# A change to a kernel

A Trainium2 kernel in raw Bass. Each change is traced through the code before it is run; then its result is given, and at the end why.

## The inputs

From the reference program:

~~~python
kernel_name = 'mk_early_fusion_d1_tok_img1024_r4_e8c935'
~~~

The reference program's inputs, by name, type and shape:

~~~text
x: float32 [32, 3, 64, 64]
txt: float32 [32, 32, 256]
L0_tok_ln1_w: float32 [768]
L0_tok_W: float32 [256, 768]
L0_tok_ln2_w: float32 [256]
L0_attn_Wq: float32 [256, 256]
L0_attn_bq: float32 [256]
L0_attn_Wk: float32 [256, 256]
L0_attn_bk: float32 [256]
L0_attn_Wv: float32 [256, 256]
L0_attn_bv: float32 [256]
L0_attn_Wo: float32 [256, 256]
L0_attn_bo: float32 [256]
L0_attn_Wks: float32 [256]
L0_attn_bks: float32 []
L0_ffn_shared_w1: float32 [256, 1024]
L0_ffn_shared_b1: float32 [1024]
L0_ffn_shared_w2: float32 [1024, 256]
L0_ffn_shared_b2: float32 [256]
L0_ffn_router_w: float32 [256, 8]
L0_ffn_router_b: float32 [8]
L0_ffn_exp_w1: float32 [8, 256, 1024]
L0_ffn_exp_b1: float32 [8, 1024]
L0_ffn_exp_w2: float32 [8, 1024, 256]
L0_ffn_exp_b2: float32 [8, 256]
~~~

## The kernel

This version passes the check below. Parts that the changes do not touch are left out, as marked.

~~~python
from contextlib import ExitStack
import numpy as np
import concourse.bass as bass
# ... lines 4 to 9 stand in the diff
ACT = mybir.ActivationFunctionType
AX = mybir.AxisListType
P = 128
IMAGES, CHANNELS, SIDE, PATCH = 32, 3, 64, 16
GRID = SIDE // PATCH
IMG_TOK = GRID * GRID
TXT_TOK = 32
SEQ = IMG_TOK + TXT_TOK
D = 256
KD = D // P
PD = CHANNELS * PATCH * PATCH
KP = PD // P
HEADS, HS = 16, 16
FF = 1024
KF = FF // P
EXPERTS, TOP = 8, 2
EPS = 1e-5
TOKENS = IMAGES * SEQ
TILES = TOKENS // P
ROUNDS = 4
R_IMG = IMAGES // ROUNDS
R_TOK = R_IMG * SEQ
R_TILES = R_TOK // P
# ... lines 33 to 44 stand in the diff
    copy(dst, src)
PRIMED = 1
def prime(engine, *sems):
    for s in sems:
        engine.sem_inc(s, PRIMED)
class Chain:
    def __init__(self, engine, sem):
        self.engine, self.sem, self.n, self.base = engine, sem, 0, 0
    def ends(self, ins):
        ins.then_inc(self.sem, 1)
        self.n += 1
        return self
    def settled(self):
        self.engine.wait_ge(self.sem, self.base + self.n)
# ... lines 59 to 61 left out
    def loop(self, i, first, per_round):
        self.base, self.n = first + i * per_round, 0
    def leave(self, first, per_round, rounds):
        assert self.n == per_round, (self.n, per_round)
        self.base, self.n = 0, first + per_round * rounds
def program(nc, a, out, stop=None, dbg=None):
    ctx = ExitStack()
    with ctx:
        def sb(name, shape, dt=F32):
            return ctx.enter_context(nc.sbuf_tensor(name, shape, dt))
        def sem(name):
# ... lines 73 to 80 stand in the diff
        parity = sb("parity", [P, 4])
        pos = sb("pos", [P, D])
        tri = sb("tri", [P, P], BF16)
        ones = sb("ones", [P, P], BF16)
        small = sb("small", [P, 64])
        vcols = sb("vcols", [P, 12])
        ln2_w = sb("ln2_w", [P, D])
        bo = sb("bo", [P, D])
# ... lines 89 to 103 stand in the diff
        v = sb("v", [P, R_IMG, P])
        lg = sb("lg", [2 * SEQ, 2, 8, SEQ])
        pr = sb("pr", [2 * SEQ, 2, 8, KPAD])
# ... lines 107 to 112 left out
        xf_s = sb("xf_s", [P, R_TILES, D])
        xf_t = sb("xf_t", [P, R_TILES, KD, P])
# ... lines 115 to 118 left out
        half = sb("half", [P, 4])
        pad = sb("pad", [1, 16])
# ... lines 121 to 129 left out
        gate = sb("gate", [P, TILES, TOP])
# ... lines 131 to 133 left out
        n_til = sb("n_til", [P, EXPERTS])
        one8 = sb("one8", [P, EXPERTS])
        end = sb("end", [P, EXPERTS])
        base = sb("base", [P, EXPERTS])
        where = sb("where", [P, TILES, EXPERTS])
        wsel = sb("wsel", [P, TILES, EXPERTS])
        slot_f = sb("slot_f", [P, TOP, TILES])
# ... lines 141 to 177 stand in the diff
            i, n = divmod(j, R_TILES)
            if n == 0:
                return dst[R_IMG * i:R_IMG * (i + 1), 0:IMG_TOK, :]
            b = R_IMG * i + 4 * (n - 1)
            return dst[b:b + 4, IMG_TOK:SEQ, :]
        @block.sync
# ... lines 184 to 190 stand in the diff
            for i in range(ROUNDS):
                sp.dma_start(h[:, R_TILES * i + 1:R_TILES * i + 3, :],
                             a["txt"].rearrange("b s d -> (b s) d")[2 * P * i:2 * P * (i + 1)]
# ... lines 194 to 203 stand in the diff
                return
# ... lines 205 to 266 stand in the diff
            pool.wait_ge(S["pool"], 2)
            inverse_root(4, 1)
# ... lines 269 to 280 stand in the diff
                        pool.wait_ge(S["pr_tr"], PRIMED + UNITS * i + u - 1)
                    else:
                        pool.wait_ge(S["pr_tr"], PRIMED + UNITS * i)
                    b = u % 2
                    g.tensor_tensor(pr[:, b, :, 0:SEQ], lg[:, b],
# ... lines 286 to 299 stand in the diff
            for j in range(TILES):
# ... lines 301 to 325 stand in the diff
            prime(act, S["pt_put"], S["xf_put"])
            for dst, src in ((ident, a["c_ident"]), (vcols, a["vcols"]), (small, a["c_small"]),
                             (parity, a["c_parity"]), (pos, a["c_pos"]), (attn_bias, a["c_bias"]),
                             (ln2_w, a["ln2_w"].partition_broadcast(P)), (bo, a["bo"].partition_broadcast(P)),
# ... lines 330 to 337 stand in the diff
            with act.Fori(0, ROUNDS) as i:
                def xn_tile(n):
                    act.wait_ge(S["xn_tr"], R_TILES * i + n + 1)
                    src = ps[:, 4 + n, 0:KD * P].rearrange("p (k c) -> p k c", k=KD)
                    for k in range(KD):
                        dst = xn_t[:, k, 0:R_TOK].rearrange("p (b t) -> p b t", t=SEQ)
# ... lines 344 to 362 left out
                def put(u):
# ... lines 364 to 368 left out
                    s.copy(p_t[:, u % 2, :], ps[0:KPAD + SEQ, 6 + u % 2, 0:8 * SEQ]).then_inc(S["pt_put"], 1)
# ... lines 370 to 378 left out
                act.wait_ge(S["rt_lg"], PRIMED + i + 1)
                s.activation(g_exp[:], g_lg[:], ACT.Exp).then_inc(S["rt_exp"], 1)
            if stop == "attn":
# ... lines 382 to 391 stand in the diff
                    if n == 0:
                        act.wait_ge(S["h_tr"], 2 * t)
                    s.activation(hg[:, 512 * n:512 * (n + 1)], hp[:, 512 * n:512 * (n + 1)], ACT.Gelu)\
                        .then_inc(S["gelu"], 1)
            def gelu0():
                for n in range(2):
                    act.wait_ge(S["hp_ready"], n + 1)
                    s.activation(hg[:, 512 * n:512 * (n + 1)], hp[:, 512 * n:512 * (n + 1)], ACT.Gelu)\
                        .then_inc(S["gelu"], 1)
# ... lines 401 to 412 left out
        def _(dve):
# ... lines 414 to 416 left out
            spare = (pad[0:1, 0:1], half[0:1, 0:1], e.tensor_copy)
            dve.wait_ge(S["px_loaded"], 16 * ROUNDS)
            for i in range(ROUNDS):
                for c in range(2):
                    ch.ends(e.bn_stats(bn[:, 2 * i + c, :], px[:, i, PD // 2 * c:PD // 2 * (c + 1)]))
            ch.settled()
            for i in range(ROUNDS):
                ch.ends(e.bn_aggr(mv[:, i, :], bn[:, 2 * i:2 * i + 2, :]))
# ... lines 425 to 431 stand in the diff
                    .then_inc(S["w_put"], 1)
            dve.wait_ge(S["rstd_ready"], 1)
            for i in range(ROUNDS):
                e.tensor_scalar(pn[:, i, :], px[:, i, :], mv[:, i, 0:1], rstd[:, i:i + 1], ALU.subtract, ALU.mult)\
# ... lines 436 to 447 left out
            e.tensor_scalar(ve[:], mv[:, :, 1], EPS, None, ALU.add).then_inc(S["ve_ready"], 1)
# ... lines 449 to 456 left out
            for i in range(ROUNDS):
                ch.ends(e.tensor_tensor(h[:, R_TILES * i, :], h[:, R_TILES * i, :], pos[:], ALU.add))
            ch.settled()
            e.memset(ones[:], 1.0).then_inc(S["tok_done"], 1)
# ... lines 461 to 466 stand in the diff
            def norm(i, k, dst, signal):
                ch.settled_alone(spare)
                for n in range(R_TILES):
                    ch.ends(e.bn_stats(bn[:, n, :], tile_of(h, R_TILES * i + n)))
# ... lines 471 to 474 left out
                e.tensor_scalar(ve[:, 0:R_TILES], mv[:, 0:R_TILES, 1], EPS, None, ALU.add).then_inc(S["ve_ready"], 1)
                dve.wait_ge(S["rstd_ready"], k)
                for n in range(R_TILES):
                    e.tensor_scalar(dst(n), tile_of(h, R_TILES * i + n), mv[:, n, 0:1], rstd[:, n:n + 1],
                                    ALU.subtract, ALU.mult).then_inc(S[signal], 1)
            per = 2 * 2 * R_TILES + 2 * UNITS + KD * 2 + R_TILES + 16
            with dve.Fori(0, ROUNDS) as i:
                ch.loop(i, first, per)
                norm(i, 2 * i + 3, lambda n: xn[:, n, :], "xn_ready")
                for k in range(KD):
                    dve.wait_ge(S["proj"], 4 * i + k + 1)
                    for par in range(2):
                        e.tensor_scalar(qx[:, k, :, par, :],
                                        ps[:, k, 0:R_TOK].rearrange("p (b q) -> p b q", q=SEQ), vcols[:, 6 + k:7 + k],
                                        parity[:, 2 + par:3 + par], ALU.add, ALU.mult).then_inc(S["proj_put"], 1)
                def shift(u):
# ... lines 491 to 502 left out
                    e.tensor_tensor(lg[:, b], lg[:, b], mx[:, b].unsqueeze(2).broadcast_to([2 * SEQ, 8, SEQ]),
                                    ALU.subtract).then_inc(S["shifted"], 1)
# ... lines 505 to 510 left out
                def select(g):
                    dve.wait_ge(S["av"], PRIMED + UNITS * i + 4 * g + 4)
                    for k in range(KD):
# ... lines 514 to 519 left out
                        for dst, at_q, n_q in (
                                (o_t[:, k, 0, 4 * IMG_TOK * g:4 * IMG_TOK * (g + 1)], 0, IMG_TOK),
                                (o_t[:, k, 1 + g, :], IMG_TOK, TXT_TOK)):
                            e.scalar_tensor_tensor(
                                dst.rearrange("p (b q) -> p b q", b=4), o2[:, :, 0, at_q:at_q + n_q], parity[:, 0:1],
                                odd[:, :, at_q:at_q + n_q], ALU.mult, ALU.add).then_inc(S["o_put"], 1)
# ... lines 526 to 530 left out
                        select(0)
                denominators(UNITS - 1)
                select(1)
# ... lines 534 to 540 stand in the diff
                    ch.ends(ins)
                    ch.settled()
                R8 = [P, R_TILES, EXPERTS]
# ... lines 544 to 565 left out
                for c in range(TOP):
                    e.tensor_tensor(pick[:, c, bass.ds(R_TILES * i, R_TILES), :],
                                    small[:, 43:43 + EXPERTS].unsqueeze(1).broadcast_to(R8),
                                    g_idf[:, :, c:c + 1].broadcast_to(R8), ALU.is_equal).then_inc(S["cnt_ready"], 1)
                ch.settled()
                dve.wait_ge(S["cnt_ready"], TOP * (i + 1))
# ... lines 572 to 574 left out
            dve.wait_ge(S["cnt_ready"], TOP * ROUNDS)
            e.tensor_tensor(cnt[:], pick[:, 0], pick[:, 1], ALU.add).then_inc(S["cnt_ready"], 1)
            dve.wait_ge(S["rank_mm"], 1)
            ch.ends(e.tensor_copy(n_e[:], ps[:, 7, 0:EXPERTS]))
            ch.settled()
            ch.ends(e.tensor_tensor(n_cmp[:], n_e[:].unsqueeze(2).broadcast_to([P, EXPERTS, TILES]),
                                    small[:, 0:TILES].unsqueeze(1).broadcast_to([P, EXPERTS, TILES]), ALU.is_gt))
# ... lines 582 to 592 stand in the diff
            ch.settled()
            for c in range(TOP):
                ch.ends(e.tensor_tensor(wsel[:], where[:], pick[:, c], ALU.mult))
                ch.settled()
                ch.ends(e.reduce_sum(slot_f[:, c], wsel[:], AX.X))
                ch.settled()
            e.tensor_copy(slot_i[:], slot_f[:]).then_inc(S["slots_ready"], 1)
            ch.ends(e.tensor_tensor(
# ... lines 601 to 627 stand in the diff
                    dve.wait_ge(S["l1"], 2 * t + n + 1)
# ... lines 629 to 669 stand in the diff
            prime(pe, S["av"], S["pr_tr"])
            pe.wait_ge(S["c_loaded"], 16 * C_LOADS)
            pe.wait_ge(S["pn_ready"], ROUNDS)
            for k in range(KP):
                if k >= 2:
                    pe.wait_ge(S["pn_put"], k - 1)
                for i in range(ROUNDS):
                    last = t_.transpose(ps[:, 7 if k % 2 == 0 else 0, P * i:P * (i + 1)],
                                        pn[:, i, P * k:P * (k + 1)], ident[:])
                last.then_inc(S["pn_tr"], 1)
            pe.wait_ge(S["w_put"], KP)
            pe.wait_ge(S["pn_put"], KP)
            for i in range(ROUNDS):
                for k in range(KP):
                    last = t_.matmul(ps[:, 1 + i, 0:D], pn_t[:, k, i, :], tw_t[:, k, :], start=k == 0, stop=k == KP - 1)
                last.then_inc(S["tok_mm"], 1)
            if stop == "tok":
                return
            pe.wait_ge(S["tok_done"], 1)
            with pe.Fori(0, ROUNDS) as i:
                pe.wait_ge(S["o_put"], PRIMED + 8 * i)
                pe.wait_ge(S["xf_put"], PRIMED + R_TILES * i)
                for n in range(R_TILES):
                    pe.wait_ge(S["xn_ready"], R_TILES * i + n + 1)
                    for k in range(KD):
                        last = t_.transpose(ps[:, 4 + n, P * k:P * (k + 1)], xn[:, n, P * k:P * (k + 1)], ident[:])
                    last.then_inc(S["xn_tr"], 1)
                pe.wait_ge(S["xn_put"], KD * R_TILES * (i + 1))
                pe.wait_ge(S["rt_lg"], PRIMED + i)
                pe.wait_ge(S["xf_ready"], PRIMED + R_TILES * i)
                for n in range(4):
                    w, r = divmod(n, 2)
                    for k in range(KD):
                        last = t_.matmul(ps[:, n, 0:R_TOK], w_t[:, w, k, P * r:P * (r + 1)], xn_t[:, k, 0:R_TOK],
                                         start=k == 0, stop=k == KD - 1)
                    last.then_inc(S["proj"], 1)
                pe.wait_ge(S["pt_put"], PRIMED + UNITS * i)
                for n in range(2):
                    for b in range(4):
                        for r in range(KD):
                            for k in range(KD):
                                at_b = SEQ * (4 * n + b)
                                last = t_.matmul(ps[KPAD * r:KPAD * (r + 1), 6 + n, P * b:P * (b + 1)],
                                                 xn_t[:, k, at_b:at_b + KPAD], w_t[:, 2, k, P * r:P * (r + 1)],
                                                 start=k == 0, stop=k == KD - 1)
                    last.then_inc(S["v_mm"], 1)
                def scores(u):
# ... lines 717 to 722 left out
                    for b in range(4):
                        for k in range(KD):
                            c = SEQ * (4 * g + b)
                            last = t_.matmul(ps[0:2 * SEQ, r, SEQ * (2 * b + k):SEQ * (2 * b + k + 1)],
# ... lines 727 to 729 left out
                def transpose_probs(u):
# ... lines 731 to 742 left out
                    last.then_inc(S["pr_tr"], 1)
                def attend(u):
                    g, r = divmod(u, 4)
                    for b in range(4):
                        for k in range(KD):
                            last = t_.matmul(ps[32 * r:32 * (r + 1), 4 + k, 2 * SEQ * b:2 * SEQ * (b + 1)],
# ... lines 749 to 751 left out
                    last.then_inc(S["av"], 1)
# ... lines 753 to 765 left out
                for n in range(R_TILES):
                    for k in range(KD):
                        last = t_.matmul(ps[:, n, 0:D], o_t[:, k, n, :], w_t[:, 3, k, :], start=k == 0, stop=k == KD - 1)
                    last.then_inc(S["wo_mm"], 1)
                for n in range(R_TILES):
                    pe.wait_ge(S["xf_ready"], PRIMED + R_TILES * i + n + 1)
                    for k in range(KD):
                        last = t_.transpose(ps[:, 4 + n, P * k:P * (k + 1)],
                                            xf_s[:, n, P * k:P * (k + 1)], ident[:])
                    last.then_inc(S["xf_tr"], 1)
                for n in range(R_TILES):
                    pe.wait_ge(S["xf_put"], PRIMED + R_TILES * i + n + 1)
                    for k in range(KD):
                        last = t_.matmul(ps[:, 3, 8 * n:8 * n + 8], xf_t[:, n, k, :], rw[:, k, :],
                                         start=k == 0, stop=k == KD - 1)
                last.then_inc(S["rt_mm"], 1)
            if stop == "attn":
                return
            pe.wait_ge(S["cnt_ready"], TOP * ROUNDS + 1)
            pe.wait_ge(S["ones_set"], 3)
            last = t_.matmul(ps[:, 6, 0:TILES * EXPERTS], tri[:], cnt[:].rearrange("p t e -> p (t e)"),
                             start=True, stop=False)
            for j in range(TILES - 1):
                last = t_.matmul(ps[:, 6, EXPERTS * (j + 1):EXPERTS * TILES].rearrange("p (t e) -> p t e", e=EXPERTS),
                                 ones[:], cnt[:, j:j + 1, :].broadcast_to([P, TILES - 1 - j, EXPERTS]),
                                 start=False, stop=j == TILES - 2)
            for j in range(TILES):
                last = t_.matmul(ps[:, 7, 0:EXPERTS], ones[:], cnt[:, j, :], start=j == 0, stop=j == TILES - 1)
            last.then_inc(S["rank_mm"], 1)
            pe.wait_ge(S["slots_ready"], 2)
            def x_transpose(t, first=False):
                pe.wait_ge(S["xs_loaded"], 16 * (t + 1))
                if not first:
                    pe.wait_ge(S["x_put"], t)
                for k in range(KD):
                    last = t_.transpose(ps[:, 5, P * k:P * (k + 1)], xs[:, P * k:P * (k + 1)], ident[:])
# ... lines 802 to 820 stand in the diff
                    pe.wait_ge(S["gelu"], 2 * t + n + 1)
                    for k in range(4):
                        c = P * (4 * n + k)
# ... lines 824 to 838 stand in the diff
            layer1(1)
            x_transpose(2)
# ... lines 841 to 857 left out
def constants():
# ... lines 859 to 862 left out
    odd = ((np.arange(P) // HS) % 2).astype(f)
    parity = np.stack([1 - odd, odd, (1 - odd) * f(HS ** -0.5), odd * f(HS ** -0.5)], 1).astype(f)
    small = np.zeros((P, 64), f)
# ... lines 866 to 872 stand in the diff
    ya, xa = yy.reshape(-1)[:, None] * omega, xx.reshape(-1)[:, None] * omega
    pe = np.concatenate([np.sin(xa), np.cos(xa), np.sin(ya), np.cos(ya)], 1).astype(f)
    return {"c_ident": np.eye(P, dtype=f), "c_bias": np.tile(bias, (2, 1)), "c_parity": parity, "c_small": small,
            "c_pos": np.tile(pe, (P // IMG_TOK, 1)),
# ... lines 877 to 901 left out
~~~

## The check

Each version is built for the chip and then run in the instruction-level simulator with its race detector on. The run must end, and the outputs must be finite and agree with the reference within bounds. A version can fail by a data race, a semaphore race, a deadlock, NaN or inf, wrong values, a read of memory that it has not written, or a refusal by the build. The simulator fills memory that was never written with NaN and refuses most reads of bytes that still belong to an earlier tile.

## Change 1, to the kernel above

~~~diff
--- before.py
+++ after.py
@@ -4,6 +4,7 @@
 from concourse import mybir
 F32 = mybir.dt.float32
 BF16 = mybir.dt.bfloat16
+F32R = mybir.dt.float32r
 I32 = mybir.dt.int32
 U32 = mybir.dt.uint32
 ALU = mybir.AluOpType
@@ -33,12 +34,13 @@
 UNITS = 8
 SLOT_TILES = TOP * TOKENS // P + EXPERTS - 1
 ALL_TILES = TILES + SLOT_TILES
-ORDERS = 1 + EXPERTS
-RING = 3
+FIRST = TILES // 2
+SORTED = FIRST + SLOT_TILES
+ORDERS = EXPERTS + 2
+RING = 2
 W1_AT, W2_AT = 0, KD * FF
-B1_AT = W2_AT + KF * D
-B2_AT = B1_AT + FF
-SLOT = B2_AT + D
+SPLIT = W2_AT + KF * D
+PIECE = 1024
 KPAD = 64
 def stand_alone(carrier):
     dst, src, copy = carrier
@@ -73,8 +75,9 @@
             return ctx.enter_context(nc.semaphore(name))
         def dram(name, shape):
             return nc.dram_tensor(name, shape, F32, kind="Internal").ap()
-        rows = dram("rows", [ALL_TILES * P, D])
-        ys = dram("ys", [ALL_TILES * P, D])
+        own = dram("own", [TOKENS, D])
+        rows = dram("rows", [SLOT_TILES * P, D])
+        ys = dram("ys", [SLOT_TILES * P, D])
         ps = ctx.enter_context(nc.psum_tensor("ps", [P, 8, 512], F32))
         ident = sb("ident", [P, P])
         attn_bias = sb("attn_bias", [2 * SEQ, SEQ])
@@ -89,15 +92,12 @@
         rb = sb("rb", [P, EXPERTS])
         rw = sb("rw", [P, KD, EXPERTS])
         w_t = sb("w_t", [P, 4, KD, D])
-        px = sb("px", [P, ROUNDS, PD])
-        pn = sb("pn", [P, ROUNDS, PD])
-        pn_t = sb("pn_t", [P, KP, ROUNDS, P])
-        tw_t = sb("tw_t", [P, KP, D])
         h = sb("h", [P, TILES, D])
         xf = sb("xf", [P, TILES, D])
-        ring = sb("ring", [P, RING, SLOT])
+        ring = sb("ring", [P, RING, 2 * SPLIT], F32R)
+        b1s = sb("b1s", [P, RING, FF])
+        b2s = sb("b2s", [P, RING, D])
         xn = sb("xn", [P, R_TILES, D])
-        hb = sb("hb", [P, R_TILES, D])
         xn_t = sb("xn_t", [P, KD, R_TOK + KPAD - SEQ])
         qx = sb("qx", [P, KD, R_IMG, 2, SEQ])
         k_t = sb("k_t", [P, KD, R_TOK])
@@ -141,37 +141,48 @@
         slot_i = sb("slot_i", [P, TOP, TILES], I32)
         t_cmp = sb("t_cmp", [1, SLOT_TILES, EXPERTS - 1])
         order_f = sb("order_f", [1, ALL_TILES])
+        at_f = sb("at_f", [1, ALL_TILES])
         need = sb("need", [1, ALL_TILES], I32)
         at = sb("at", [1, ALL_TILES], I32)
-        t_sub = sb("t_sub", [1, ALL_TILES, 2])
+        t_alt = sb("t_alt", [1, SLOT_TILES, EXPERTS - 1])
         free_f = sb("free_f", [1, EXPERTS])
-        free_i = sb("free_i", [1, EXPERTS], I32)
-        zero = sb("zero", [P, D])
+        free_i = sb("free_i", [1, 2, EXPERTS], I32)
+        with ExitStack() as early:
+            def sb_early(name, shape):
+                return early.enter_context(nc.sbuf_tensor(name, shape, F32))
+            px = sb_early("px", [P, ROUNDS, PD])
+            pn = sb_early("pn", [P, ROUNDS, PD])
+            pn_t = sb_early("pn_t", [P, KP, ROUNDS, P])
+            tw_t = sb_early("tw_t", [P, KP, D])
+        raw = sb("raw", [P, SPLIT])
+        hp = sb("hp", [P, FF])
+        hg = sb("hg", [P, FF])
+        h_hi = sb("h_hi", [P, KF, P], F32R)
+        h_lo = sb("h_lo", [P, KF, P], F32R)
+        x_hi = sb("x_hi", [P, KD, P], F32R)
+        x_lo = sb("x_lo", [P, KD, P], F32R)
         xs = sb("xs", [P, D])
-        x_t = sb("x_t", [P, KD, P])
-        spare = px[:].rearrange("p i d -> p (i d)")
-        hp, hg = spare[:, 0:FF], spare[:, FF:2 * FF]
-        h_t = spare[:, 2 * FF:3 * FF].rearrange("p (k c) -> p k c", k=KF)
         y = sb("y", [P, D])
-        ysh = pn[:, 0:2, 0:D]
-        yr = pn[:, 2:4, 0:TOP * D].rearrange("p b (c d) -> p b c d", c=TOP)
+        yr = sb("yr", [P, 2, TOP, D])
+        sm_tri = xf_t[:, 0, 0, :]
         S = {n: sem(n) for n in (
-            "c_loaded", "px_loaded", "w_loaded", "txt_loaded", "r0_loaded", "r1_loaded", "r2_loaded",
+            "c_loaded", "px_loaded", "w_loaded", "txt_loaded", "raw1_loaded", "raw2_loaded",
+            "b1_0", "b1_1", "b2_0", "b2_1", "w_hi", "w_lo", "pad_set",
             "zeroed", "zero_set", "ones_set", "vec", "pool",
             "w_put", "pn_ready", "pn_tr", "pn_put", "tok_mm", "tok_taken", "tok_done",
             "ve_ready", "rstd_ready", "xn_ready", "xn_tr", "xn_put", "proj", "proj_put", "v_mm", "v_put",
             "scores", "logits", "shifted", "expd", "recip", "probs", "pr_tr", "pt_put", "av", "o_put",
             "wo_mm", "hb_ready", "h_ready", "xf_ready", "xf_kept", "xf_tr", "xf_put", "rt_mm", "rt_lg", "rt_exp",
-            "xf_stored", "rank_mm", "cnt_ready", "slots_ready", "scattered", "weights_ready",
-            "xs_loaded", "x_tr", "x_put", "l1", "hp_ready", "gelu", "h_tr", "ht_put", "l2", "y_ready",
-            "y_stored", "ysh0_loaded", "ysh1_loaded", "yr0_loaded", "yr1_loaded", "combined", "out_stored")}
-        ysh_loaded = [S["ysh0_loaded"], S["ysh1_loaded"]]
+            "xf_stored", "rank_mm", "cnt_ready", "slots_ready", "scattered", "w1_ready", "w2_ready",
+            "xs_loaded", "x_tr", "x_high", "x_put", "l1", "hp_ready", "gelu", "h_tr", "ht_hi", "ht_put", "l2", "y_ready",
+            "y_stored", "yr0_loaded", "yr1_loaded", "combined", "out_stored")}
         yr_loaded = [S["yr0_loaded"], S["yr1_loaded"]]
-        ring_loaded = [S["r0_loaded"], S["r1_loaded"], S["r2_loaded"]]
+        b1_loaded, b2_loaded = [S["b1_0"], S["b1_1"]], [S["b2_0"], S["b2_1"]]
+        COMBINED = [j for b in range(FIRST) for j in (b, FIRST + b)]
         block = ctx.enter_context(nc.Block())
         C_LOADS = 10
         def weights_of(o):
-            if o == 0:
+            if o in (0, ORDERS - 1):
                 return a["shared_w1"], a["shared_w2"], a["shared_b1"], a["shared_b2"]
             return tuple(a[n][o - 1] for n in ("exp_w1", "exp_w2", "exp_b1", "exp_b2"))
         def tile_rows(dst, j):
@@ -184,7 +195,7 @@
         def _(sp):
             for i in range(ROUNDS):
                 sp.dma_start(px[:, i], a["patches"][P * i:P * (i + 1), :]).then_inc(S["px_loaded"], 16)
-            sp.dma_start(xs[:, 0:P], a["c_tri"]).then_inc(S["w_loaded"], 16)
+            sp.dma_start(sm_tri, a["c_tri"]).then_inc(S["w_loaded"], 16)
             sp.dma_start(tw_t[:], a["tok_w"].rearrange("(k p) d -> p k d", p=P)).then_inc(S["w_loaded"], 16)
             for n, name in enumerate(("wq", "wk", "wv", "wo")):
                 sp.dma_start(w_t[:, n], a[name].rearrange("(k p) d -> p k d", p=P)).then_inc(S["w_loaded"], 16)
@@ -194,10 +205,10 @@
                              .rearrange("(n p) d -> p n d", p=P)).then_inc(S["txt_loaded"], 16)
             if stop == "tok":
                 return
-            rows_v = rows.rearrange("(t p) d -> p t d", p=P)
+            own_v = own.rearrange("(t p) d -> p t d", p=P)
             for i in range(ROUNDS):
                 sp.wait_ge(S["xf_kept"], PRIMED + R_TILES * (i + 1))
-                sp.dma_start(rows_v[:, R_TILES * i:R_TILES * (i + 1), :], xf[:, R_TILES * i:R_TILES * (i + 1), :])\
+                sp.dma_start(own_v[:, R_TILES * i:R_TILES * (i + 1), :], xf[:, R_TILES * i:R_TILES * (i + 1), :])\
                     .then_inc(S["xf_stored"], 16)
             if stop == "attn":
                 sp.wait_ge(S["xf_stored"], 16 * ROUNDS)
@@ -205,62 +216,72 @@
             sp.wait_ge(S["xf_stored"], 16 * ROUNDS)
             ys_v = ys.rearrange("(t p) d -> t p d", p=P)
             rows_t = rows.rearrange("(t p) d -> t p d", p=P)
-            def load(t, first=False):
+            own_t = own.rearrange("(t p) d -> t p d", p=P)
+            def load(t, table, row, first=False):
                 if not first:
                     sp.wait_ge(S["x_tr"], t)
-                sp.dma_start(xs[:], rows_t[bass.ds(t, 1)].rearrange("o p d -> (o p) d")).then_inc(S["xs_loaded"], 16)
-            def store(t):
-                sp.wait_ge(S["y_ready"], t + 1)
-                sp.dma_start(ys_v[bass.ds(t, 1)].rearrange("o p d -> (o p) d"), y[:]).then_inc(S["y_stored"], 16)
-            load(0, first=True)
-            for t in range(1, 4):
-                load(t)
-            with sp.Fori(4, TILES) as t:
-                load(t)
-                store(t - 4)
+                sp.dma_start(xs[:], table[bass.ds(row, 1)].rearrange("o p d -> (o p) d")).then_inc(S["xs_loaded"], 16)
+            def store(n):
+                sp.wait_ge(S["y_ready"], FIRST + n + 1)
+                sp.dma_start(ys_v[bass.ds(n, 1)].rearrange("o p d -> (o p) d"), y[:]).then_inc(S["y_stored"], 16)
+            load(0, own_t, 0, first=True)
+            with sp.Fori(1, FIRST) as t:
+                load(t, own_t, t)
             sp.wait_ge(S["scattered"], 16 * TOP * TILES)
-            with sp.Fori(TILES, ALL_TILES) as t:
-                load(t)
-                store(t - 4)
-            for t in range(ALL_TILES - 4, ALL_TILES):
-                store(t)
-            for j in range(TILES):
-                if j >= 2:
-                    sp.wait_ge(S["combined"], j - 1)
-                else:
-                    sp.wait_ge(S["y_stored"], 16 * ALL_TILES)
-                sp.dma_start(ysh[:, j % 2, :], ys_v[j]).then_inc(ysh_loaded[j % 2], 16)
-                if j >= 1:
-                    sp.wait_ge(S["combined"], j)
-                    sp.dma_start(tile_rows(out, j - 1), h[:, j - 1, :]).then_inc(S["out_stored"], 16)
-            sp.wait_ge(S["combined"], TILES)
-            sp.dma_start(tile_rows(out, TILES - 1), h[:, TILES - 1, :]).then_inc(S["out_stored"], 16)
+            for n in range(4):
+                load(FIRST + n, rows_t, n)
+            with sp.Fori(4, SLOT_TILES) as n:
+                load(FIRST + n, rows_t, n)
+                store(n - 4)
+            for n in range(4):
+                load(SORTED + n, own_t, FIRST + n)
+                store(SLOT_TILES - 4 + n)
+            for n in range(4, FIRST):
+                load(SORTED + n, own_t, FIRST + n)
+            for n, j in enumerate(COMBINED):
+                sp.wait_ge(S["combined"], n + 1)
+                sp.dma_start(tile_rows(out, j), h[:, j, :]).then_inc(S["out_stored"], 16)
             sp.wait_ge(S["out_stored"], 16 * TILES)
         @block.gpsimd
         def _(pool):
             g = nc.gpsimd
             prime(pool, S["probs"], S["xf_kept"])
-            g.memset(zero[:], 0.0).then_inc(S["zero_set"], 1)
+            g.memset(xf_s[:, 0, :], 0.0).then_inc(S["zero_set"], 1)
             g.memset(half[:], -0.5).then_inc(S["pool"], 1)
             g.memset(one8[:], 1.0).then_inc(S["ones_set"], 1)
             g.memset(pr[:], 0.0).then_inc(S["pool"], 1)
             g.memset(xn_t[:, :, R_TOK:], 0.0).then_inc(S["ones_set"], 1)
             g.memset(order_f[:], 0.0).then_inc(S["ones_set"], 1)
-            def load_weights(o):
-                w1, w2, b1, b2 = weights_of(o)
-                s = o % RING
-                done = ring_loaded[s]
-                g.dma_start(ring[:, s, W1_AT:W2_AT].rearrange("p (k f) -> p k f", k=KD),
-                            w1.rearrange("(k p) f -> p k f", p=P)).then_inc(done, 16)
-                g.dma_start(ring[:, s, W2_AT:B1_AT].rearrange("p (k d) -> p k d", k=KF),
-                            w2.rearrange("(k p) d -> p k d", p=P)).then_inc(done, 16)
-                g.dma_start(ring[:, s, B1_AT:B2_AT], b1.partition_broadcast(P)).then_inc(done, 16)
-                g.dma_start(ring[:, s, B2_AT:SLOT], b2.partition_broadcast(P)).then_inc(done, 16)
-            def tell_weights(o):
-                pool.wait_ge(ring_loaded[o % RING], 64 * (o // RING + 1))
-                pool.sem_inc(S["weights_ready"], 1)
+            g.memset(at_f[:], 0.0).then_inc(S["ones_set"], 1)
+            W_DST = ((raw[:, W1_AT:W2_AT].rearrange("p (k f) -> p k f", k=KD), S["raw1_loaded"]),
+                     (raw[:, W2_AT:SPLIT].rearrange("p (k d) -> p k d", k=KF), S["raw2_loaded"]))
+            def load_raw(o, layer):
+                dst, loaded = W_DST[layer]
+                g.dma_start(dst, weights_of(o)[layer].rearrange("(k p) c -> p k c", p=P)).then_inc(loaded, 16)
+            def load_bias(o, layer):
+                dst, loaded = ((b1s, b1_loaded), (b2s, b2_loaded))[layer]
+                g.dma_start(dst[:, o % RING, :], weights_of(o)[2 + layer].partition_broadcast(P))\
+                    .then_inc(loaded[o % RING], 16)
+            def low_part(piece, dst, n):
+                hi = dst(0)
+                pool.wait_ge(S["w_hi"], n + 1)
+                g.tensor_tensor(dst(SPLIT), piece, hi.bitcast(F32), ALU.subtract).then_inc(S["w_lo"], 1)
+            PIECES = SPLIT // PIECE
+            def split_layer(o, layer):
+                pool.wait_ge(W_DST[layer][1], 16 * (o + 1))
+                for c in range(PIECES // 2 * layer, PIECES // 2 * (layer + 1)):
+                    def dst(low):
+                        return ring[:, o % RING, PIECE * c + low:PIECE * (c + 1) + low]
+                    piece = raw[:, PIECE * c:PIECE * (c + 1)]
+                    g.tensor_scalar(dst(0), piece, 1.0, 0.0, ALU.mult, ALU.add).then_inc(S["w_hi"], 1)
+                    low_part(piece, dst, PIECES * o + c)
+                pool.wait_ge(S["w_lo"], PIECES * o + PIECES // 2 * (layer + 1))
+            def tell_weights(o, layer):
+                pool.wait_ge((b1_loaded, b2_loaded)[layer][o % RING], 16 * (o // RING + 1))
+                pool.sem_inc((S["w1_ready"], S["w2_ready"])[layer], 1)
             for o in range(RING):
-                load_weights(o)
+                for layer in range(2):
+                    load_bias(o, layer)
             def inverse_root(n, k):
                 pool.wait_ge(S["ve_ready"], k)
                 g.tensor_tensor(rstd[:, 0:n], ve[:, 0:n], half[:, 0:n], ALU.pow).then_inc(S["rstd_ready"], 1)
@@ -269,12 +290,15 @@
             inverse_root(4, 2)
             if stop == "tok":
                 return
+            pool.wait_ge(S["tok_done"], 1)
+            for layer in range(2):
+                load_raw(0, layer)
             with pool.Fori(0, ROUNDS) as i:
                 inverse_root(R_TILES, 2 * i + 3)
                 pool.wait_ge(S["xn_ready"], R_TILES * (i + 1))
                 for n in range(R_TILES):
-                    g.tensor_tensor(hb[:, n, :], h[:, bass.ds(R_TILES * i + n, 1), :].rearrange("p o d -> p (o d)"),
-                                    bo[:], ALU.add).then_inc(S["hb_ready"], 1)
+                    h_n = h[:, bass.ds(R_TILES * i + n, 1), :].rearrange("p o d -> p (o d)")
+                    g.tensor_tensor(h_n, h_n, bo[:], ALU.add).then_inc(S["hb_ready"], 1)
                 for u in range(UNITS):
                     pool.wait_ge(S["recip"], UNITS * i + u + 1)
                     if u >= 2:
@@ -286,14 +310,20 @@
                                     rs[:, b].unsqueeze(2).broadcast_to([2 * SEQ, 8, SEQ]), ALU.mult)\
                         .then_inc(S["probs"], 1)
                 inverse_root(R_TILES, 2 * i + 4)
+                for layer in range(2):
+                    pool.wait_ge(W_DST[layer][1], 16)
+                piece = raw[:, bass.ds(PIECE * i, PIECE)]
+                g.tensor_tensor(ring[:, 0, bass.ds(PIECE * i, PIECE)], piece, piece, ALU.max)\
+                    .then_inc(S["w_hi"], 1)
+                low_part(piece, lambda low: ring[:, 0, bass.ds(PIECE * i + low, PIECE)], i)
                 for n in range(R_TILES):
                     pool.wait_ge(S["xf_ready"], PRIMED + R_TILES * i + n + 1)
                     g.tensor_copy(xf[:, bass.ds(R_TILES * i + n, 1), :].rearrange("p o d -> p (o d)"), xf_s[:, n, :])\
                         .then_inc(S["xf_kept"], 1)
-            if stop == "attn":
-                for o in range(RING):
-                    tell_weights(o)
-                return
+            pool.wait_ge(S["w_lo"], PIECES)
+            for layer in range(2):
+                tell_weights(0, layer)
+                load_raw(1, layer)
             pool.wait_ge(S["zeroed"], 16)
             pool.wait_ge(S["slots_ready"], 1)
             pool.wait_ge(S["xf_kept"], PRIMED + TILES)
@@ -301,25 +331,32 @@
                 for c in range(TOP):
                     g.indirect_dma_start(rows, bass.IndirectOffsetOnAxis(slot_i[:, c, j:j + 1], 0),
                                          xf[:, j, :], None).then_inc(S["scattered"], 16)
-            for o in range(RING):
-                tell_weights(o)
-            for o in range(RING, ORDERS):
-                if o == RING:
-                    pool.wait_ge(S["y_ready"], TILES)
-                else:
-                    done = pool.value_load(free_i[0:1, o - RING - 1:o - RING], min_val=TILES, max_val=ALL_TILES)
-                    pool.wait_ge(S["y_ready"], done)
-                    g.tensor_tensor(pad[0:1, o:o + 1], half[0:1, 0:1], half[0:1, 1:2], ALU.add)
-                load_weights(o)
-                tell_weights(o)
-            pool.wait_ge(S["y_stored"], 16 * ALL_TILES)
-            for j in range(TILES):
-                if j >= 2:
-                    pool.wait_ge(S["combined"], j - 1)
+            for o in range(1, ORDERS):
+                for layer in range(2):
+                    if o >= RING:
+                        gone = (S["hp_ready"], S["y_ready"])[layer]
+                        if o == RING:
+                            pool.wait_ge(gone, (2 - layer) * FIRST)
+                        else:
+                            e_ = o - RING - 1
+                            done = pool.value_load(free_i[0:1, 1 - layer, e_:e_ + 1], min_val=FIRST,
+                                                   max_val=2 * ALL_TILES)
+                            pool.wait_ge(gone, done)
+                            g.tensor_tensor(pad[0:1, o:o + 1], half[0:1, 0:1], half[0:1, 1:2], ALU.add)\
+                                .then_inc(S["pad_set"], 1)
+                        load_bias(o, layer)
+                    split_layer(o, layer)
+                    tell_weights(o, layer)
+                    if o + 1 < ORDERS:
+                        load_raw(o + 1, layer)
+            pool.wait_ge(S["y_stored"], 16 * SLOT_TILES)
+            for n, j in enumerate(COMBINED):
+                if n >= 2:
+                    pool.wait_ge(S["combined"], n - 1)
                 for c in range(TOP):
-                    g.indirect_dma_start(yr[:, j % 2, c, :], None, ys,
+                    g.indirect_dma_start(yr[:, n % 2, c, :], None, ys,
                                          bass.IndirectOffsetOnAxis(slot_i[:, c, j:j + 1], 0))\
-                        .then_inc(yr_loaded[j % 2], 16)
+                        .then_inc(yr_loaded[n % 2], 16)
         @block.scalar
         def _(act):
             s = nc.scalar
@@ -330,8 +367,8 @@
                              (rb, a["rb"].partition_broadcast(P)), (rw, a["rw"].rearrange("(k p) e -> p k e", p=P))):
                 act.dma_start(dst[:], src).then_inc(S["c_loaded"], 16)
             act.wait_ge(S["zero_set"], 1)
-            act.dma_start(rows.rearrange("(t p) d -> p t d", p=P)[:, TILES:, :],
-                          zero[:].unsqueeze(1).broadcast_to([P, SLOT_TILES, D])).then_inc(S["zeroed"], 16)
+            act.dma_start(rows.rearrange("(t p) d -> p t d", p=P)[:],
+                          xf_s[:, 0, :].unsqueeze(1).broadcast_to([P, SLOT_TILES, D])).then_inc(S["zeroed"], 16)
             if stop == "tok":
                 return
             act.wait_ge(S["ones_set"], 3)
@@ -382,10 +419,12 @@
                 return
             def x_evac(t):
                 act.wait_ge(S["x_tr"], t + 1)
-                s.copy(x_t[:].rearrange("p k c -> p (k c)"), ps[:, 5, 0:KD * P]).then_inc(S["x_put"], 1)
+                s.copy(x_hi[:].rearrange("p k c -> p (k c)"), ps[:, 5, 0:KD * P]).then_inc(S["x_high"], 1)
             def h_evac(t):
-                act.wait_ge(S["h_tr"], 2 * t + 1)
-                s.copy(h_t[:, 0:4].rearrange("p k c -> p (k c)"), ps[:, 2, :]).then_inc(S["ht_put"], 1)
+                for n in range(2):
+                    act.wait_ge(S["h_tr"], 2 * t + n + 1)
+                    s.copy(h_hi[:, 4 * n:4 * n + 4].rearrange("p k c -> p (k c)"), ps[:, 2 + n, :])\
+                        .then_inc(S["ht_hi"], 1)
             def gelu(t):
                 for n in range(2):
                     act.wait_ge(S["hp_ready"], 2 * t + n + 1)
@@ -425,7 +464,7 @@
             ch.settled()
             e.tensor_scalar(ve[:], mv[:, :, 1], EPS, None, ALU.add).then_inc(S["ve_ready"], 1)
             dve.wait_ge(S["w_loaded"], 16 * 6)
-            ch.ends(e.tensor_copy(tri[:], xs[:, 0:P]))
+            ch.ends(e.tensor_copy(tri[:], sm_tri))
             dve.wait_ge(S["c_loaded"], 16 * C_LOADS)
             for k in range(KP):
                 e.tensor_scalar(tw_t[:, k, :], tw_t[:, k, :], vcols[:, k:k + 1], None, ALU.mult)\
@@ -461,6 +500,7 @@
             if stop == "tok":
                 return
             dve.wait_ge(S["txt_loaded"], 16 * ROUNDS)
+            dve.wait_ge(S["zeroed"], 16)
             first = ch.n
             def tile_of(buf, t):
                 return buf[:, bass.ds(t, 1), :].rearrange("p o d -> p (o d)")
@@ -534,7 +574,8 @@
                 dve.wait_ge(S["hb_ready"], R_TILES * (i + 1))
                 for n in range(R_TILES):
                     dve.wait_ge(S["wo_mm"], R_TILES * i + n + 1)
-                    ch.ends(e.tensor_tensor(tile_of(h, R_TILES * i + n), ps[:, n, 0:D], hb[:, n, :], ALU.add))
+                    ch.ends(e.tensor_tensor(tile_of(h, R_TILES * i + n), ps[:, n, 0:D],
+                                            tile_of(h, R_TILES * i + n), ALU.add))
                 dve.wait_ge(S["xf_kept"], PRIMED + R_TILES * i)
                 norm(i, 2 * i + 4, lambda n: xf_s[:, n, :], "xf_ready")
                 def step(ins):
@@ -582,11 +623,13 @@
             ch.settled()
             ch.ends(e.reduce_sum(n_til[:], n_cmp[:], AX.X))
             ch.settled()
+            ch.ends(e.tensor_scalar(n_til[:], n_til[:], 1.0, None, ALU.max))
+            ch.settled()
             ch.ends(e.tensor_tensor_scan(end[:], one8[:], n_til[:], 0.0, ALU.mult, ALU.add))
             ch.settled()
             ch.ends(e.tensor_tensor(base[:], end[:], n_til[:], ALU.subtract))
             ch.settled()
-            ch.ends(e.tensor_scalar(base[:], base[:], float(P), float(TOKENS), ALU.mult, ALU.add))
+            ch.ends(e.tensor_scalar(base[:], base[:], float(P), None, ALU.mult))
             ch.settled()
             ch.ends(e.tensor_tensor(where[:], ps[:, 6, 0:TILES * EXPERTS].rearrange("p (t e) -> p t e", e=EXPERTS),
                                     base[:].unsqueeze(1).broadcast_to([P, TILES, EXPERTS]), ALU.add))
@@ -601,27 +644,32 @@
                 t_cmp[:], small[0:1, 12:12 + SLOT_TILES].unsqueeze(2).broadcast_to([1, SLOT_TILES, EXPERTS - 1]),
                 end[0:1, 0:EXPERTS - 1].unsqueeze(1).broadcast_to([1, SLOT_TILES, EXPERTS - 1]), ALU.is_ge))
             ch.settled()
-            dve.wait_ge(S["ones_set"], 3)
-            ch.ends(e.reduce_sum(order_f[:, TILES:], t_cmp[:], AX.X))
-            ch.settled()
-            ch.ends(e.tensor_scalar(order_f[:, TILES:], order_f[:, TILES:], 1.0, None, ALU.add))
-            ch.settled()
-            for n in range(2):
-                ch.ends(e.tensor_scalar(t_sub[:, :, n], order_f[:], float(RING * (n + 1)), -float(RING),
-                                        ALU.is_ge, ALU.mult))
+            dve.wait_ge(S["ones_set"], 4)
+            ch.ends(e.reduce_sum(order_f[:, FIRST:SORTED], t_cmp[:], AX.X))
+            ch.ends(e.tensor_tensor(t_alt[:], t_cmp[:], small[0:1, 51:50 + EXPERTS].unsqueeze(1)
+                                    .broadcast_to([1, SLOT_TILES, EXPERTS - 1]), ALU.mult))
+            ch.settled()
+            ch.ends(e.reduce_sum(at_f[:, FIRST:SORTED], t_alt[:], AX.X))
+            ch.settled()
+            ch.ends(e.tensor_scalar(at_f[:, FIRST:SORTED], at_f[:, FIRST:SORTED], -1.0, 1.0, ALU.mult, ALU.add))
+            ch.ends(e.tensor_scalar(order_f[:, FIRST:SORTED], order_f[:, FIRST:SORTED], 1.0, None, ALU.add))
+            ch.ends(e.tensor_scalar(order_f[:, SORTED:], order_f[:, SORTED:], float(ORDERS - 1), None, ALU.add))
+            ch.ends(e.tensor_scalar(at_f[:, SORTED:], at_f[:, SORTED:], float((ORDERS - 1) % RING), None, ALU.add))
+            ch.ends(e.tensor_scalar(free_f[:], end[0:1, :], float(FIRST), None, ALU.add))
+            ch.settled()
             ch.ends(e.tensor_scalar(need[:], order_f[:], 1.0, None, ALU.add))
-            ch.settled()
-            ch.ends(e.tensor_tensor(order_f[:], order_f[:], t_sub[:, :, 0], ALU.add))
-            ch.settled()
-            ch.ends(e.tensor_tensor(order_f[:], order_f[:], t_sub[:, :, 1], ALU.add))
-            ch.settled()
-            ch.ends(e.tensor_copy(at[:], order_f[:]))
-            ch.ends(e.tensor_scalar(free_f[:], end[0:1, :], float(TILES), None, ALU.add))
-            ch.settled()
-            e.tensor_copy(free_i[:], free_f[:]).then_inc(S["slots_ready"], 1)
+            ch.ends(e.tensor_copy(at[:], at_f[:]))
+            ch.ends(e.tensor_scalar(free_i[:, 1, :], free_f[:], 2.0, None, ALU.mult))
+            ch.settled()
+            e.tensor_copy(free_i[:, 0, :], free_f[:]).then_inc(S["slots_ready"], 1)
             dve.wait_ge(S["slots_ready"], 2)
             def slot_of(t):
                 return dve.value_load(at[0:1, bass.ds(t, 1)], min_val=0, max_val=RING - 1)
+            def x_evac(t):
+                dve.wait_ge(S["x_high"], t + 1)
+                e.tensor_tensor(x_lo[:].rearrange("p k c -> p (k c)"), ps[:, 5, 0:KD * P],
+                                x_hi[:].rearrange("p k c -> p (k c)").bitcast(F32), ALU.subtract)\
+                    .then_inc(S["x_put"], 1)
             def bias1(t, started=True):
                 s_ = slot_of(t)
                 for n in range(2):
@@ -629,41 +677,74 @@
                     if started:
                         dve.wait_ge(S["gelu"], 2 * t - 1 + n)
                     e.tensor_tensor(hp[:, 512 * n:512 * (n + 1)], ps[:, n, :],
-                                    ring[:, bass.ds(s_, 1), B1_AT + 512 * n:B1_AT + 512 * (n + 1)]
+                                    b1s[:, bass.ds(s_, 1), 512 * n:512 * (n + 1)]
                                     .rearrange("p o f -> p (o f)"), ALU.add).then_inc(S["hp_ready"], 1)
             def h_evac(t):
-                dve.wait_ge(S["h_tr"], 2 * t + 2)
-                e.tensor_copy(h_t[:, 4:8].rearrange("p k c -> p (k c)"), ps[:, 3, :]).then_inc(S["ht_put"], 1)
-            def bias2(t, stored=True):
+                for n in range(2):
+                    dve.wait_ge(S["ht_hi"], 2 * t + n + 1)
+                    e.tensor_tensor(h_lo[:, 4 * n:4 * n + 4].rearrange("p k c -> p (k c)"), ps[:, 2 + n, :],
+                                    h_hi[:, 4 * n:4 * n + 4].rearrange("p k c -> p (k c)").bitcast(F32),
+                                    ALU.subtract).then_inc(S["ht_put"], 1)
+            def bias2(t):
                 s_ = slot_of(t)
                 dve.wait_ge(S["l2"], t + 1)
-                if stored:
-                    dve.wait_ge(S["y_stored"], 16 * t)
-                e.tensor_tensor(y[:], ps[:, 4, 0:D], ring[:, bass.ds(s_, 1), B2_AT:SLOT]
+                e.tensor_tensor(y[:], ps[:, 4, 0:D], b2s[:, bass.ds(s_, 1), :]
                                 .rearrange("p o f -> p (o f)"), ALU.add).then_inc(S["y_ready"], 1)
-            bias1(0, started=False)
-            bias1(1)
-            h_evac(0)
-            bias1(2)
-            bias2(0, stored=False)
-            h_evac(1)
-            with dve.Fori(3, ALL_TILES) as t:
-                bias1(t)
-                bias2(t - 2)
-                h_evac(t - 1)
-            bias2(ALL_TILES - 2)
-            h_evac(ALL_TILES - 1)
-            bias2(ALL_TILES - 1)
-            for j in range(TILES):
-                dve.wait_ge(ysh_loaded[j % 2], 16 * (j // 2 + 1))
-                ch.ends(e.tensor_tensor(h[:, j, :], h[:, j, :], ysh[:, j % 2, :], ALU.add))
+            def shared_out(t, h_j):
                 ch.settled()
-                dve.wait_ge(yr_loaded[j % 2], 16 * TOP * (j // 2 + 1))
-                ch.ends(e.scalar_tensor_tensor(h[:, j, :], yr[:, j % 2, 0, :], gate[:, j, 0:1], h[:, j, :],
+                bias2(t)
+                dve.wait_ge(S["y_ready"], t + 1)
+                ch.ends(e.tensor_tensor(h_j, h_j, y[:], ALU.add))
+            def sorted_out(t):
+                dve.wait_ge(S["y_stored"], 16 * (t - FIRST))
+                bias2(t)
+            def combine(n):
+                j = COMBINED[n]
+                dve.wait_ge(yr_loaded[n % 2], 16 * TOP * (n // 2 + 1))
+                ch.settled()
+                ch.ends(e.scalar_tensor_tensor(h[:, j, :], yr[:, n % 2, 0, :], gate[:, j, 0:1], h[:, j, :],
                                                ALU.mult, ALU.add))
                 ch.settled()
-                e.scalar_tensor_tensor(h[:, j, :], yr[:, j % 2, 1, :], gate[:, j, 1:2], h[:, j, :],
+                e.scalar_tensor_tensor(h[:, j, :], yr[:, n % 2, 1, :], gate[:, j, 1:2], h[:, j, :],
                                        ALU.mult, ALU.add).then_inc(S["combined"], 1)
+            x_evac(0)
+            bias1(0, started=False)
+            x_evac(1)
+            bias1(1)
+            x_evac(2)
+            h_evac(0)
+            first = ch.n
+            with dve.Fori(2, FIRST + 2) as t:
+                ch.loop(t - 2, first, 1)
+                bias1(t)
+                x_evac(t + 1)
+                shared_out(t - 2, tile_of(h, t - 2))
+                h_evac(t - 1)
+            ch.leave(first, 1, FIRST)
+            bias1(FIRST + 2)
+            x_evac(FIRST + 3)
+            ch.settled()
+            bias2(FIRST)
+            h_evac(FIRST + 1)
+            with dve.Fori(FIRST + 3, SORTED + 2) as t:
+                bias1(t)
+                x_evac(t + 1)
+                sorted_out(t - 2)
+                h_evac(t - 1)
+            dve.wait_ge(S["y_stored"], 16 * SLOT_TILES)
+            for t in range(SORTED + 2, ALL_TILES + 2):
+                if t < ALL_TILES:
+                    bias1(t)
+                if t + 1 < ALL_TILES:
+                    x_evac(t + 1)
+                shared_out(t - 2, h[:, t - 2 - SLOT_TILES, :])
+                if t - 1 < ALL_TILES:
+                    h_evac(t - 1)
+                if t > SORTED + 2:
+                    for n in range(2):
+                        combine(2 * (t - 3 - SORTED) + n)
+            for n in range(2):
+                combine(TILES - 2 + n)
         @block.tensor
         def _(pe):
             t_ = nc.tensor
@@ -802,19 +883,27 @@
                 last.then_inc(S["x_tr"], 1)
             def slot_of(t):
                 return pe.value_load(at[0:1, bass.ds(t, 1)], min_val=0, max_val=RING - 1)
+            def in_parts(dst, hi, lo, w, chunks):
+                parts = ((lo, 0), (hi, SPLIT), (hi, 0))
+                for c, (x_part, low) in enumerate(parts):
+                    for k in range(chunks):
+                        ins = t_.matmul(dst, x_part[:, k, :], w(k, low), start=(c, k) == (0, 0),
+                                        stop=(c, k) == (2, chunks - 1))
+                return ins
+            def weights(s_, w_at, n):
+                return ring[:, bass.ds(s_, 1), w_at:w_at + n].rearrange("p o f -> p (o f)")
+            def need_of(t):
+                return pe.value_load(need[0:1, bass.ds(t, 1)], min_val=1, max_val=ORDERS)
             def layer1(t):
-                n_w = pe.value_load(need[0:1, bass.ds(t, 1)], min_val=1, max_val=ORDERS)
+                n_w = need_of(t)
                 s_ = slot_of(t)
-                pe.wait_ge(S["weights_ready"], n_w)
+                pe.wait_ge(S["w1_ready"], n_w)
                 pe.wait_ge(S["x_put"], t + 1)
                 pe.wait_ge(S["hp_ready"], 2 * t)
                 for n in range(2):
-                    for k in range(KD):
-                        w_at = W1_AT + FF * k + 512 * n
-                        last = t_.matmul(ps[:, n, :], x_t[:, k, :],
-                                         ring[:, bass.ds(s_, 1), w_at:w_at + 512].rearrange("p o f -> p (o f)"),
-                                         start=k == 0, stop=k == KD - 1)
-                    last.then_inc(S["l1"], 1)
+                    in_parts(ps[:, n, :], x_hi, x_lo,
+                             lambda k, low: weights(s_, W1_AT + FF * k + 512 * n + low, 512), KD)\
+                        .then_inc(S["l1"], 1)
             def h_transpose(t):
                 pe.wait_ge(S["ht_put"], 2 * t)
                 for n in range(2):
@@ -824,15 +913,13 @@
                         last = t_.transpose(ps[:, 2 + n, P * k:P * (k + 1)], hg[:, c:c + P], ident[:])
                     last.then_inc(S["h_tr"], 1)
             def layer2(t):
+                n_w = need_of(t)
                 s_ = slot_of(t)
+                pe.wait_ge(S["w2_ready"], n_w)
                 pe.wait_ge(S["ht_put"], 2 * t + 2)
                 pe.wait_ge(S["y_ready"], t)
-                for k in range(KF):
-                    w_at = W2_AT + D * k
-                    last = t_.matmul(ps[:, 4, 0:D], h_t[:, k, :],
-                                     ring[:, bass.ds(s_, 1), w_at:w_at + D].rearrange("p o f -> p (o f)"),
-                                     start=k == 0, stop=k == KF - 1)
-                last.then_inc(S["l2"], 1)
+                in_parts(ps[:, 4, 0:D], h_hi, h_lo, lambda k, low: weights(s_, W2_AT + D * k + low, D), KF)\
+                    .then_inc(S["l2"], 1)
             x_transpose(0, first=True)
             layer1(0)
             x_transpose(1)
@@ -866,7 +953,7 @@
     small[:, 0:TILES] = P * np.arange(TILES)
     small[:, 12:12 + SLOT_TILES] = np.arange(SLOT_TILES)
     small[:, 43:43 + EXPERTS] = np.arange(EXPERTS)
-    small[:, 63] = -0.5
+    small[:, 51:50 + EXPERTS] = (-1.0) ** np.arange(EXPERTS - 1)
     omega = np.arange(D // 4, dtype=f) / f(D // 4 - 1)
     omega = (f(1) / np.power(f(10000.0), omega)).astype(f)
     yy, xx = np.meshgrid(np.arange(GRID, dtype=f), np.arange(GRID, dtype=f), indexing="ij")
~~~

### Trace

1. Hunks in order.
- Constants: F32R; FIRST=6, SORTED=37, ORDERS=10, RING=2, SPLIT=4096, PIECE=1024.
- DRAM: `own` joins; `rows` and `ys` shrink to 31 tiles.
- SBUF: `ring` is F32R [P,2,8192]; b1s, b2s and at_f are new; hb and zero go; px, pn, pn_t, tw_t sit in an inner ExitStack, with raw, hp, hg, h_hi/lo, x_hi/lo, xs, y, yr allocated after it closes.
- SP: loads from `own`, then `rows`, then `own`; stores only sorted tiles.
- Pool: zero source in xf_s, raw loads, splitting into high and low parts, bo added into h, new weight protocol.
- ACT: x_hi, h_hi. DVE: slot tables, x_lo, h_lo, shared_out, combine. PE: three-part matmuls.

2. Space. Old: ring 3*5376*4=64512, early four 43008, hb/zero/xs/x_t/y 7168; sum 114688. New: ring 65536, b1s+b2s 10240, then the larger of 43008 (early) and 40960 (raw 16384, hp/hg/h_hi/h_lo 16384, x_hi/x_lo/xs/y 4096, yr 4096); sum 118784. Growth is about 4 KiB plus t_alt. The printed larger remaining tensors add to roughly 73 KiB, so the known total is near 190 KiB against about 208 usable; the full sum includes declarations left out.

3. Could raw be written while px, pn, pn_t or tw_t are still read? Pool issues `load_raw(0, layer)` after `wait_ge(S["tok_done"], 1)`. PE reads pn_t and tw_t up to `tok_mm`; the DVE lines consuming it are partly left out, but the printed `ch.settled()` stands before the tok_done memset, and h is built from those matmuls. px feeds pn on DVE before that. The tenants xs, hp and y start much later.

4. `sm_tri` is xf_t[:,0,0,:], 128 fp32. SP writes it, DVE waits w_loaded 96 and copies it before tok_done; ACT fills xf_t only after PE transposes that follow tok_done. The zero source xf_s[:,0,:] is read by the ACT DMA; DVE now has `wait_ge(S["zeroed"], 16)` before its first norm. Both reuses are ordered.

5. hb removal. Pool adds bo into h after xn_ready reaches 3(i+1), so norm's reads of h are over. DVE waits hb_ready 3(i+1) before `ps + h`. Round 0 waits 3, round 3 waits 12. The count of `ch.ends` per round is unchanged.

6. Order 0 weights. Four rounds each split one 1024 piece: w_hi goes 1..4, and low_part waits i+1. After the loop, w_lo 4 is awaited, then raw is reloaded. For o=1 layer 0, pieces 0,1 wait w_hi 5,6 and then w_lo 6; layer 1 ends at w_lo 8. o=9 layer 1 ends at 40. raw1_loaded for o is 16(o+1), with one load in flight per semaphore. Each raw overwrite follows the w_lo wait, and each high part had its own wait.

7. Ring reuse. o=2 (slot 0) waits hp_ready 12, then y_ready 6: tiles 0..5 are finished with w1/b1s, then w2/b2s. o=3 reads free_i[1][0]=2(end0+6) for hp_ready and free_i[0][0]=end0+6 for y_ready, which are order 1's last uses. o=9 uses expert 6, the former tenant of slot 1. Is free_i read too early after only slots_ready 1? The hp_ready 12 wait at o=2 comes from DVE work after slots_ready 2, so no.

8. Slot table. Order 1 gives at=1; one ended expert gives 1-1=0; two give 1; seven give 0, which is 8%2. The last six tiles get need=10, at=1=9%2. small[51:58] has seven entries clear of 43:51. ones_set has four increments: one8, xn_t, order_f, at_f; DVE waits 4. `max` with 1 keeps the tile total at most 31: with z empty experts it is at most 24+(8-z-1)+z.

9. Deadlock between pool and PE? Take one tile per expert: layer1(8), order 3, needs w1_ready 4. Pool must first pass order 2 layer 1 (y_ready 6, tile 5) and hp_ready 14 (tile 6). DVE performs bias2(5) in trip t=7, before bias1(8). In general order o's w1 needs y of order o-3, at most tile t-3, because every order has a tile. This is what the `max` secures. Order 9 for tile 37 needs at most tile 34.

10. SP against DVE. sorted_out(6+m) waits y_stored 16m, so store(m-1). SP issues that after load(9+m), which waits x_tr 9+m, transpose 8+m; DVE already did bias1(8+m) in that trip. Final: y_stored 496 needs store(30), after load(40), x_tr 40. x_evac(39) ran at t=38, so transpose 39 is complete.

11. DVE starts x_evac(0), bias1(0), x_evac(1), bias1(1), x_evac(2), h_evac(0); the PE start x_transpose(0), layer1(0), x_transpose(1), then layer1(1), x_transpose(2) matches. PE waits x_put before reusing bank 5, and x_put follows x_high, so both readers are done. x_hi(t) is written after x_tr(t+1); the Trainium skill's TensorE page says matmuls complete in program order, so layer1(t-1) is finished.

12. Banks 2 and 3: ACT reads bank 2, signals ht_hi 2t+1, then reads bank 3 while DVE reads bank 2. Different banks; the skill's PSUM page makes only same bank and quadrant collide. DVE takes bank 3 after ht_hi 2t+2. h_transpose waits ht_put 2t, which covers both. Bodies of the PE and ACT steady loops are left out.

13. Arithmetic: lo*Whi, hi*Wlo, hi*Whi, with low parts at +SPLIT, start only on the first and stop on the last. Both operands are F32R and written by computing engines with that output dtype; no DMA writes them. Subtractions view the high part as F32. x_lo and h_lo take one PSUM input each.

14. y and h. First loop: base=first+(t-2), one end per trip, six trips, leave matches. bias2(6) follows ch.settled. Epilogue t=39..44 updates h 6..11; t=40 combines j=0,6; t=44 combines 4,10; the tail does 5,11. yr_loaded counts are 32(n//2+1), and pool waits combined n-1 for slot reuse. Gathers start after y_stored 496.

15. pad is written twice per o on Pool with pad_set never awaited. Between the two, split_layer waits on completions of later Pool instructions, and the bytes stay on partition 0, one core's share. An ordering objection there is unlikely, though it rests on in-order completion in that core.

16. No fault is established. The riskiest new access is the reload of a ring half under two-slot reuse; `pool.wait_ge(gone, done)` with hp_ready for w1 and y_ready for w2 closes it. Residual risk lies in space, builder rules for F32R and freed handles, and the unseen loops. The forecast is a pass.

Verdict before the run: it passes the check (chance of passing: 77 in 100).

### Result

The version was refused by the build.

~~~text
AssertionError: tensor_tensor on nc.gpsimd: max with in0 dt.float32, in1 dt.float32 and out dt.float32r has no Pool-engine datapath: with a floating-point out the Pool engine runs only pow, or add, subtract and mult on floating-point inputs (neuron-cc: NCC_IBIR766 "the Pool engine only supports pow/add/subtract/mult for float TensorTensor", or NCC_IXCG966 / NCC_IXCG083 when in0 is a 32- or 64-bit integer); use nc.vector.tensor_tensor
  line 986, in kernel: arrays = build(nc, inputs)
  line 980, in build: program(nc, aps, out, **kw)
  line 245, in program: @block.gpsimd
  line 316, in _: g.tensor_tensor(ring[:, 0, bass.ds(PIECE * i, PIECE)], piece, piece, ALU.max)\
~~~

## Trying a fix

The message refuses one Pool `tensor_tensor`: `max` with two float32 inputs and a float32r output. Pool has only pow, add, subtract and mult there. The message places it at line 316, which the change added to split order 0's weights inside the round loop: `piece, piece, ALU.max` served as a rounding copy into `ring`. Nothing ran, so counts and timing play no part.

A repair has to supply the same rounded high part, with the one `w_hi` increment that `low_part` awaits. `split_layer` already does this for orders 1 to 9 with `g.tensor_scalar(dst(0), piece, 1.0, 0.0, ALU.mult, ALU.add)`; that form keeps the engine, the addresses and the signal. Moving the copy to Vector would need new waits. The printed Pool subtractions use a listed operation, and the other new `max` is on Vector.

~~~diff
--- before.py
+++ after.py
@@ -314,5 +314,5 @@
                     pool.wait_ge(W_DST[layer][1], 16)
                 piece = raw[:, bass.ds(PIECE * i, PIECE)]
-                g.tensor_tensor(ring[:, 0, bass.ds(PIECE * i, PIECE)], piece, piece, ALU.max)\
+                g.tensor_scalar(ring[:, 0, bass.ds(PIECE * i, PIECE)], piece, 1.0, 0.0, ALU.mult, ALU.add)\
                     .then_inc(S["w_hi"], 1)
                 low_part(piece, lambda low: ring[:, 0, bass.ds(PIECE * i + low, PIECE)], i)
~~~

Multiplying by 1.0 and adding 0.0 leaves the value to be rounded by the float32r output, so `low_part` gets the same high part, and `w_hi` still reaches 4 after four rounds. No space or count changes. The build stopped before the later `tensor_scalar` calls and the three-part matmuls, so a second refusal or a race may have been hidden, chiefly around reused bytes or `pad`. A pass remains more likely. Chance of passing: 83 in 100.

The patched version passed the check.

The run confirms that the refusal sat in the one replaced line, and that the float32r `tensor_scalar` on Pool, in the round loop and in `split_layer`, passes the build and the simulator; nothing was run on a chip. The patch cures the fault for the check. The split stays on Pool at its place in the round with its `w_hi` increment, so no part of the change and no overlap is given up.

## Why change 1 failed

The deciding rule is the build's own, stated in its message: the Pool engine takes a floating-point `tensor_tensor` for a short list of operations. Before the change no such call stood here: `load_weights` brought the weights into `ring` by DMA, and Pool split nothing.

On a chip. The build refuses this version, so no program exists and nothing reaches a chip.

The trace in hindsight. Step 6 let the fault pass, though its counts hold. It reduced the new line to "Four rounds each split one 1024 piece" and counted `w_hi` and `w_lo` without quoting the operation. Step 13 then accepted the float32r tensors as "written by computing engines with that output dtype" and named neither engine nor opcode. Both left open whether Pool runs the operation. The call is the only printed Pool `tensor_tensor` outside pow, add, subtract and mult, and it differs in form from the line of `split_layer` that does the same job, which was a sign to look twice. Step 16 left "builder rules for F32R" as a residual risk without testing the one odd opcode, and its forecast of a pass was wrong.

Step 15 is loose too: `pad` is written twice per `o` only for `o` from 3 to 9, since the branch `o == RING` writes none. The sums of step 2 and the counts of steps 7, 9 and 14 stand on a recount, and the patched version passed with all of them unchanged.

To carry over. When a change adds work on Pool, check the opcode of each new `tensor_tensor` against the message's list for a floating-point output (pow, or add, subtract and mult on floating-point inputs), even where the operation only copies, as a max of a tensor with itself does.
